# A change to a kernel

A Trainium2 kernel in raw Bass. Each change is traced through the code before it is run; then its result is given, and at the end why.

## The inputs

From the reference program:

~~~python
kernel_name = 'mk_rec_standalone_d1_rec_r8_a6f00c'
_drawn_inputs = setup_inputs
def setup_inputs(seed: int=0):
    np.random.seed(seed)
    _w = jnp.asarray
    def _rec_inputs():
        import jax
        import jax.numpy as jnp
        _rk = jax.random.key(seed)
        r_sequence_ids = jax.random.randint(jax.random.fold_in(_rk, 1), (1024, 200), 35, 109962, jnp.int32)
        return r_sequence_ids
    r_sequence_ids = _rec_inputs()
    def _L0_rec_setup():
        import jax, jax.numpy as jnp
        import numpy as np
        N_ITEMS = 12500
        HIDDEN = 512
        BATCH = 64
        SEQ = 200
        key = jax.random.key(seed)
        k1, k2, k3 = jax.random.split(key, 3)
        sequence_ids = jax.random.randint(k1, (BATCH, SEQ), 0, 13750, dtype=jnp.int64 if jax.config.jax_enable_x64 else jnp.int32)
        emb_table = jax.random.normal(k2, (N_ITEMS, HIDDEN), dtype=jnp.float32) * 0.02
        proj_w = jax.random.normal(k3, (HIDDEN, N_ITEMS), dtype=jnp.float32) * 0.02
        proj_b = jnp.zeros((N_ITEMS,), dtype=jnp.float32)
        return {'sequence_ids': sequence_ids, 'emb_table': emb_table, 'proj_w': proj_w, 'proj_b': proj_b}
    _L0_rec_all = _L0_rec_setup()
    _L0_rec_in = {k: v for k, v in _L0_rec_all.items() if k in ('emb_table', 'proj_w', 'proj_b')}
    del _L0_rec_all
    return {'r_sequence_ids': r_sequence_ids, 'L0_rec_emb_table': _L0_rec_in['emb_table'], 'L0_rec_proj_w': _L0_rec_in['proj_w'], 'L0_rec_proj_b': _L0_rec_in['proj_b']}
def setup_inputs(seed=0):
    import zlib
    import numpy as np
    out = dict(_drawn_inputs(seed))
    spreads = {'L0_rec_proj_b': (0.0, 0.1)}
    factors = {'L0_rec_emb_table': 2.918, 'L0_rec_proj_w': 2.914}
    for name, (base, spread) in spreads.items():
        noise = np.random.default_rng([zlib.crc32(name.encode()), seed]).standard_normal(out[name].shape)
        drawn = base * np.exp(spread * noise) if base else spread * noise
        out[name] = jnp.asarray(drawn.astype(out[name].dtype))
    for name, factor in factors.items():
        out[name] = (out[name] * factor).astype(out[name].dtype)
    return out
~~~

## The kernel

This version passes the check below.

~~~python
import concourse.bass as bass
from concourse import mybir
from contextlib import ExitStack
def mean_embedding_projection(nc, ids, table, proj, bias, out, FAST=36,
                              JOIN=(0, 5, 10, 15, 20, 24, 29, 33)):
    F32, F32R, BF16 = mybir.dt.float32, mybir.dt.float32r, mybir.dt.bfloat16
    I32, U32 = mybir.dt.int32, mybir.dt.uint32
    ALU, ACT, AX = mybir.AluOpType, mybir.ActivationFunctionType, mybir.AxisListType
    P = 128
    USERS, SEQ = ids.shape
    ITEMS, HID = table.shape
    TILES = USERS // P
    K = HID // P
    TOP = 8
    BW = 500
    NB = ITEMS // BW
    CH = 4
    BACK = 2
    TURNS = TOP // BACK
    LISTED = -(-FAST // TOP) * TOP
    PARTS = FAST // CH
    CHUNKS = PARTS * TILES
    SORT_AT = (2, 3, 4, 5, 6)
    BLOCKS = JOIN[-1] + NB
    RAW, SPLIT, BIAS, STAGE, ROWS, LISTS = 2, 4, 3, 2, 4, 2
    POOL_TILES = 4
    BANKS = 6
    LEAD_W = 5
    LEAD_BIAS = 2
    PART_AT = (0, 32, 64)
    BIAS_ROWS = PART_AT[-1] + NB
    LEAD_LOW = SPLIT - 1
    HIGH_AFTER, LOW_AFTER, BIAS_AFTER = (5, 7), (4, 6), (2, 3)
    MORE = -(-(SEQ - FAST) // TOP)
    AGAIN = LISTED - FAST
    KEY_OPS = 4
    SORT_OPS = KEY_OPS + 2 * (LISTED // TOP)
    assert NB <= PART_AT[1] and BIAS_ROWS <= P
    assert len(SORT_AT) == LISTED // TOP and CH == 4 and PARTS >= 3 and NB * BW == ITEMS and PARTS * CH == FAST and TOP % CH == 0 and PARTS * POOL_TILES % ROWS == 0
    assert len(JOIN) == TILES and JOIN[0] == 0 and TILES % POOL_TILES == 0 and POOL_TILES % LISTS == 0
    def tiles(q):
        here = [t for t in range(TILES) if JOIN[t] <= q < JOIN[t] + NB]
        return here[0], len(here)
    def after_block(q):
        return sum(tiles(x)[1] for x in range(q + 1))
    most_tiles = max(tiles(q)[1] for q in range(BLOCKS))
    def due(q):
        def step(c):
            t, j = divmod(c, PARTS)
            return max(0, JOIN[t - 1] - 2 - (j + 1) * (JOIN[t - 1] - JOIN[t]) // PARTS)
        return [c for c in range(PARTS, CHUNKS) if step(c) == q]
    assert sorted(sum(map(due, range(BLOCKS)), [])) == list(range(PARTS, CHUNKS))
    def gathered(c):
        return CH * (c // ROWS + 1)
    w_view = proj.rearrange("(k p) n -> p k n", p=P)
    out_view = out.rearrange("(m p) n -> p m n", p=P)
    ids_view = ids.rearrange("(m p) s -> p m s", p=P)
    bias_view = bias.rearrange("(b n) -> b n", n=BW)
    ctx = ExitStack()
    with ctx:
        def sb(name, shape, dt):
            return ctx.enter_context(nc.sbuf_tensor(name, shape, dt))
        def sem(name):
            return ctx.enter_context(nc.semaphore(name))
        ids_sb = sb("ids_sb", [P, TILES, SEQ], I32)
        shift = sb("shift", [P, SEQ], F32)
        key = sb("key", [P, SEQ], F32)
        top = sb("top", [P, LISTED], F32)
        index = sb("index", [P, LISTS, LISTED], U32)
        count = sb("count", [P, TILES], F32)
        count1 = sb("count1", [P, TILES], F32)
        inv_count = sb("inv_count", [P, TILES], F32)
        limit = sb("limit", [P, MORE], I32)
        over = sb("over", [P, TILES, MORE], F32)
        ones = sb("ones", [P, 1], F32)
        zero = sb("zero", [P, 1], F32)
        hit = sb("hit", [1, TILES, MORE], F32)
        rounds_f = sb("rounds_f", [1, 2 * TILES], F32)
        need = sb("need", [1, 2 * TILES], I32)
        rows = sb("rows", [P, ROWS, CH, HID], F32)
        sums = sb("sums", [P, CH, HID], F32)
        total = sb("total", [P, HID], F32)
        mean = sb("mean", [P, HID], F32)
        ident = sb("ident", [P, P], F32)
        mean_hi = sb("mean_hi", [P, TILES, K * P], F32R)
        mean_lo = sb("mean_lo", [P, TILES, K * P], F32R)
        fb_key = sb("fb_key", [P, SEQ + AGAIN], F32)
        fb_top = sb("fb_top", [P, TOP], F32)
        fb_index = sb("fb_index", [P, TOP], U32)
        fb_rows = sb("fb_rows", [P, BACK + 1, HID], F32)
        w_raw = sb("w_raw", [P, RAW, K, BW], F32)
        w_hi = sb("w_hi", [P, SPLIT, K, BW], F32R)
        w_lo = sb("w_lo", [P, SPLIT, K, BW], F32R)
        bias_raw = sb("bias_raw", [BIAS_ROWS, BW], F32)
        bias_parts = sb("bias_parts", [BIAS_ROWS, BW], BF16)
        pick = sb("pick", [BIAS_ROWS, NB], BF16)
        bias_sb = sb("bias_sb", [P, BIAS, BW], F32)
        stage = sb("stage", [P, STAGE, most_tiles, BW], F32)
        valid = stage[:, 0].rearrange("p m n -> p (m n)")[:, 0:TILES * SEQ].rearrange("p (t s) -> p t s", t=TILES)
        acc = ctx.enter_context(nc.psum_tensor("acc", [P, BANKS, 512], F32))
        turned = ctx.enter_context(nc.psum_tensor("turned", [P, K * P], F32))
        overs = turned[0:1]
        spread = ctx.enter_context(nc.psum_tensor("spread", [P, 512], F32))
        s_ids0 = sem("first_ids_loaded")
        s_ids = sem("ids_loaded")
        s_const = sem("constants_set")
        s_ident = sem("identity_built")
        s_sort = sem("sort_steps")
        s_index = sem("index_ready")
        s_count = sem("count_steps")
        s_overs = sem("overs_summed")
        s_need = sem("needs_ready")
        s_zeroed = sem("chunks_zeroed")
        s_rows = [sem(f"rows_gathered{i}") for i in range(ROWS)]
        s_summed = sem("chunks_summed")
        s_folded = sem("sums_folded")
        s_mean = sem("means_ready")
        s_turned = sem("means_turned")
        s_mean_hi = sem("mean_hi_ready")
        s_mean_lo = sem("mean_lo_ready")
        s_fb = [sem(f"branch_steps{t}") for t in range(TILES)]
        s_fb_go = sem("branch_index_ready")
        s_fb_rows = sem("branch_rows_gathered")
        s_pool_passed = sem("pool_passed")
        s_dve_passed = sem("dve_passed")
        s_raw = [sem(f"w_loaded{i}") for i in range(RAW)]
        s_bias_zero = sem("bias_rows_zeroed")
        s_bias_raw = sem("bias_loaded")
        s_bias_hi = sem("bias_high_ready")
        s_bias_parts = sem("bias_split_steps")
        s_pick = sem("pick_steps")
        s_spread = sem("bias_spread")
        s_bias = sem("bias_ready")
        s_w_hi = sem("w_hi_ready")
        s_w_lo = sem("w_lo_ready")
        s_product = sem("products_done")
        s_moved = sem("banks_freed")
        s_stored = [sem(f"stored{i}") for i in range(STAGE)]
        block = ctx.enter_context(nc.Block())
        def further(engine, t):
            return (engine.value_load(need[0:1, bass.ds(t + TILES, 1)], min_val=0, max_val=MORE),
                    engine.value_load(need[0:1, bass.ds(t, 1)], min_val=0, max_val=MORE * TILES))
        @block.sync
        def _(sp):
            def load_w(q):
                if q >= RAW:
                    sp.wait_ge(s_w_lo, q - RAW + 1)
                sp.dma_start(w_raw[:, q % RAW], w_view[:, :, bass.ts(q % NB, BW)]).then_inc(s_raw[q % RAW], 16)
            sp.dma_start(ids_sb[:, 0], ids_view[:, 0]).then_inc(s_ids0, 16)
            sp.dma_start(ids_sb[:, 1:], ids_view[:, 1:]).then_inc(s_ids, 16)
            sp.wait_ge(s_bias_zero, 1)
            for at in PART_AT:
                sp.dma_start(bias_raw[at:at + NB], bias_view).then_inc(s_bias_raw, 16)
            for q in range(LEAD_W):
                load_w(q)
            for q in range(BLOCKS):
                if q + LEAD_W < BLOCKS:
                    load_w(q + LEAD_W)
                first, n = tiles(q)
                sp.wait_ge(s_moved, BANKS + after_block(q))
                sp.dma_start(out_view[:, first:first + n, bass.ts(q % NB, BW)],
                             stage[:, q % STAGE, 0:n]).then_inc(s_stored[q % STAGE], 16)
            for i in range(STAGE):
                sp.wait_ge(s_stored[i], 16 * len(range(i, BLOCKS, STAGE)))
        @block.gpsimd
        def _(pool):
            def alone():
                pool.sem_inc(s_pool_passed, 1)
            pool.memset(ident[:], 0.0).then_inc(s_ident, 1)
            pool.wait_ge(s_ident, 1)
            pool.affine_select(out=ident[:], in_=ident[:], compare_op=ALU.not_equal, fill=1.0, base=0,
                               pattern=[[-1, P]], channel_multiplier=1).then_inc(s_ident, 1)
            pool.iota(limit[:], pattern=[[TOP, MORE]], base=FAST, channel_multiplier=0).then_inc(s_ident, 1)
            def gather(dst, column):
                return pool.indirect_dma_start(
                    out=dst, out_offset=None, in_=table,
                    in_offset=bass.IndirectOffsetOnAxis(ap=column, axis=0),
                    bounds_check=ITEMS - 1, oob_is_err=False)
            with pool.Fori(0, TILES // POOL_TILES) as i:
                for tt in range(POOL_TILES):
                    t = POOL_TILES * i + tt
                    for j in range(PARTS):
                        buf = (PARTS * tt + j) % ROWS
                        if CH * j % TOP == 0:
                            pool.wait_ge(s_index, LISTED // TOP * t + (CH * j // TOP + 1))
                        pool.wait_ge(s_zeroed, PARTS * t + (j + 1))
                        alone()
                        for c in range(CH):
                            gather(rows[:, buf, c, :], index[:, tt % LISTS, CH * j + c:CH * j + c + 1]).then_inc(
                                s_rows[buf], 16)
                    pool.wait_ge(s_need, 1)
                    rounds, rounds_before = further(pool, t)
                    with pool.If(rounds > 0):
                        with pool.Fori(0, rounds) as r:
                            for turn in range(TURNS):
                                pool.wait_ge(s_fb_go, TURNS * (rounds_before + r) + (turn + 1))
                                alone()
                                for c in range(BACK):
                                    gather(fb_rows[:, c, :], fb_index[:, BACK * turn + c:BACK * turn + c + 1]).then_inc(
                                        s_fb_rows, 16)
        @block.scalar
        def _(act):
            def clear(c):
                if c >= ROWS:
                    act.wait_ge(s_summed, c - ROWS + 1)
                nc.scalar.activation(rows[:, c % ROWS].rearrange("p c d -> p (c d)"),
                                     zero[:, 0:1].to_broadcast([P, CH * HID]), ACT.Copy).then_inc(s_zeroed, 1)
            def w_high(q):
                if q >= SPLIT:
                    act.wait_ge(s_product, after_block(q - SPLIT))
                act.wait_ge(s_raw[q % RAW], 16 * (q // RAW + 1))
                nc.scalar.activation(w_hi[:, q % SPLIT], w_raw[:, q % RAW], ACT.Copy).then_inc(s_w_hi, 1)
            def mean_high(t):
                act.wait_ge(s_turned, t + 1)
                nc.scalar.activation(mean_hi[:, t], turned[:], ACT.Copy).then_inc(s_mean_hi, 1)
            def bias_copy(q):
                act.wait_ge(s_spread, q + 1)
                if q >= BIAS:
                    act.wait_ge(s_moved, BANKS + after_block(q - BIAS))
                nc.scalar.activation(bias_sb[:, q % BIAS], spread[:, 0:BW], ACT.Copy).then_inc(s_bias, 1)
            act.wait_ge(s_const, 1)
            for c in range(ROWS):
                clear(c)
            act.wait_ge(s_bias_raw, 16 * len(PART_AT))
            nc.scalar.activation(bias_parts[:], bias_raw[:], ACT.Copy).then_inc(s_bias_hi, 1)
            for q in range(RAW):
                w_high(q)
            for c in range(PARTS):
                clear(c + ROWS)
                if c in BIAS_AFTER:
                    bias_copy(BIAS_AFTER.index(c))
                if c in HIGH_AFTER:
                    w_high(RAW + HIGH_AFTER.index(c))
            mean_high(0)
            for q in range(BLOCKS):
                if q + LEAD_BIAS < BLOCKS:
                    bias_copy(q + LEAD_BIAS)
                for c in due(q):
                    if c + ROWS < CHUNKS:
                        clear(c + ROWS)
                if q + SPLIT < BLOCKS:
                    w_high(q + SPLIT)
                if q + 2 in JOIN:
                    mean_high(JOIN.index(q + 2))
        @block.vector
        def _(dve):
            def alone():
                dve.sem_inc(s_dve_passed, 1)
            def keys(dst, t, step, at):
                dve.tensor_scalar(shift[:], ids_sb[:, t], 0.0, float(ITEMS), ALU.is_lt, ALU.mult).then_inc(step, 1)
                dve.wait_ge(step, at + 1)
                dve.tensor_tensor(dst, shift[:], ids_sb[:, t], ALU.add).then_inc(step, 1)
                dve.wait_ge(step, at + 2)
                dve.tensor_scalar(dst, dst, 0.0, -1.0, ALU.max, ALU.mult).then_inc(step, 1)
                dve.wait_ge(step, at + 3)
                dve.tensor_scalar(dst, dst, float(ITEMS), 0.0, ALU.add, ALU.max).then_inc(step, 1)
                dve.wait_ge(step, at + 4)
            def sort(t, rounds=range(LISTED // TOP)):
                at = SORT_OPS * t
                if 0 in rounds:
                    keys(key[:], t, s_sort, at)
                for r in rounds:
                    eight = top[:, TOP * r:TOP * (r + 1)]
                    dve.max(eight, key[:]).then_inc(s_sort, 1)
                    dve.wait_ge(s_sort, at + KEY_OPS + 2 * r + 1)
                    dve.tensor_scalar(index[:, t % LISTS, TOP * r:TOP * (r + 1)], eight, -1.0, float(ITEMS),
                                      ALU.mult, ALU.add).then_inc(s_index, 1)
                    dve.match_replace(key[:], eight, key[:], -1.0).then_inc(s_sort, 1)
                    dve.wait_ge(s_sort, at + KEY_OPS + 2 * r + 2)
            def add_chunk(c):
                t, j = divmod(c, PARTS)
                if j == 0:
                    return
                if j == 1:
                    dve.wait_ge(s_rows[(c - 1) % ROWS], 16 * gathered(c - 1))
                else:
                    dve.wait_ge(s_summed, c)
                dve.wait_ge(s_rows[c % ROWS], 16 * gathered(c))
                dve.tensor_tensor(sums[:], rows[:, (c - 1) % ROWS] if j == 1 else sums[:], rows[:, c % ROWS],
                                  ALU.add).then_inc(s_summed, 2 if j == 1 else 1)
                if j == PARTS - 1:
                    half = CH // 2
                    dve.wait_ge(s_summed, c + 1)
                    dve.tensor_tensor(sums[:, 0:half], sums[:, 0:half], sums[:, half:], ALU.add).then_inc(s_folded, 1)
                    dve.wait_ge(s_folded, 2 * t + 1)
                    dve.tensor_tensor(total[:], sums[:, 0], sums[:, 1], ALU.add).then_inc(s_folded, 1)
            def mean_of(t):
                dve.wait_ge(s_folded, 2 * (t + 1))
                rounds, rounds_before = further(dve, t)
                with dve.If(rounds > 0):
                    keys(fb_key[:, 0:SEQ], t, s_fb[t], 0)
                    at = KEY_OPS
                    for r in range(LISTED // TOP):
                        dve.max(fb_top[:], fb_key[:, 0:SEQ]).then_inc(s_fb[t], 1)
                        dve.wait_ge(s_fb[t], at + 2 * r + 1)
                        dve.match_replace(fb_key[:, 0:SEQ], fb_top[:], fb_key[:, 0:SEQ], -1.0).then_inc(s_fb[t], 1)
                        dve.wait_ge(s_fb[t], at + 2 * r + 2)
                    at += 2 * (LISTED // TOP) + 1
                    dve.tensor_copy(fb_key[:, SEQ:], fb_top[:, TOP - AGAIN:]).then_inc(s_fb[t], 1)
                    dve.wait_ge(s_fb[t], at)
                    per_round = 2 * TURNS + 2
                    with dve.Fori(0, rounds) as r:
                        step = per_round * r + at
                        dve.max(fb_top[:], fb_key[:]).then_inc(s_fb[t], 1)
                        dve.wait_ge(s_fb[t], step + 1)
                        alone()
                        dve.match_replace(fb_key[:], fb_top[:], fb_key[:], -1.0).then_inc(s_fb[t], 1)
                        dve.tensor_scalar(fb_index[:], fb_top[:], -1.0, float(ITEMS), ALU.mult, ALU.add)
                        for turn in range(TURNS):
                            dve.memset(fb_rows[:, 0:BACK, :], 0.0).then_inc(s_fb_go, 1)
                            done = TURNS * (rounds_before + r) + (turn + 1)
                            dve.wait_ge(s_fb_rows, 16 * BACK * done)
                            dve.tensor_reduce(fb_rows[:, BACK, :],
                                              fb_rows[:, 0:BACK, :].rearrange("p c d -> p d c"),
                                              AX.X, ALU.add).then_inc(s_fb[t], 1)
                            dve.wait_ge(s_fb[t], step + (2 + 2 * turn + 1))
                            dve.tensor_tensor(total[:], total[:], fb_rows[:, BACK, :], ALU.add).then_inc(s_fb[t], 1)
                            dve.wait_ge(s_fb[t], step + (2 + 2 * turn + 2))
                            alone()
                dve.tensor_scalar(mean[:], total[:], inv_count[:, t:t + 1], None, ALU.mult).then_inc(s_mean, 1)
            def mean_low(t):
                dve.wait_ge(s_mean_hi, t + 1)
                dve.tensor_tensor(mean_lo[:, t], turned[:], mean_hi[:, t].bitcast(F32), ALU.subtract).then_inc(
                    s_mean_lo, 1)
            def w_low(q):
                dve.wait_ge(s_w_hi, q + 1)
                dve.tensor_tensor(w_lo[:, q % SPLIT], w_raw[:, q % RAW], w_hi[:, q % SPLIT].bitcast(F32),
                                  ALU.subtract).then_inc(s_w_lo, 1)
            def move_out(q):
                first, n = tiles(q)
                dve.wait_ge(s_bias, q + 1)
                if q >= STAGE:
                    dve.wait_ge(s_stored[q % STAGE], 16 * (q // STAGE))
                for r in range(after_block(q) - n, after_block(q)):
                    m = r - (after_block(q) - n)
                    dve.wait_ge(s_product, r + 1)
                    dve.tensor_tensor(stage[:, q % STAGE, m], acc[:, r % BANKS, 0:BW],
                                      bias_sb[:, q % BIAS], ALU.add).then_inc(s_moved, 1)
            dve.memset(zero[:], 0.0).then_inc(s_const, 1)
            dve.memset(bias_raw[:], 0.0).then_inc(s_bias_zero, 1)
            dve.memset(ones[:], 1.0).then_inc(s_moved, BANKS)
            dve.wait_ge(s_ids0, 16)
            sort(0)
            dve.wait_ge(s_ids, 16)
            dve.tensor_scalar(valid, ids_sb[:], float(ITEMS), None, ALU.is_lt).then_inc(s_count, 1)
            dve.wait_ge(s_count, 1)
            dve.tensor_reduce(count[:], valid, AX.X, ALU.add).then_inc(s_count, 1)
            dve.wait_ge(s_count, 2)
            dve.wait_ge(s_ident, 3)
            dve.tensor_tensor(over[:], count[:].rearrange("p (t o) -> p t o", o=1).to_broadcast([P, TILES, MORE]),
                              limit[:].rearrange("p (o r) -> p o r", o=1).to_broadcast([P, TILES, MORE]),
                              ALU.is_gt).then_inc(s_count, 1)
            dve.tensor_scalar(count1[:], count[:], 1.0, None, ALU.max).then_inc(s_count, 1)
            dve.wait_ge(s_count, 4)
            dve.reciprocal(inv_count[:], count1[:]).then_inc(s_count, 1)
            dve.wait_ge(s_ident, 2)
            low, lowest = (slice(at, at + NB) for at in PART_AT[1:])
            dve.tensor_tensor(pick[:], ident[0:BIAS_ROWS, 0:NB], ident[0:BIAS_ROWS, low], ALU.add).then_inc(s_pick, 1)
            dve.wait_ge(s_pick, 1)
            dve.tensor_tensor(pick[:], pick[:], ident[0:BIAS_ROWS, lowest], ALU.add).then_inc(s_pick, 1)
            dve.wait_ge(s_bias_hi, 1)
            dve.tensor_tensor(bias_parts[low], bias_raw[low], bias_parts[low], ALU.subtract)
            dve.tensor_tensor(bias_raw[lowest], bias_raw[lowest], bias_parts[lowest], ALU.subtract).then_inc(s_bias_parts, 1)
            dve.wait_ge(s_bias_parts, 1)
            dve.tensor_copy(bias_parts[lowest], bias_raw[lowest]).then_inc(s_bias_parts, 1)
            dve.wait_ge(s_bias_parts, 2)
            dve.tensor_tensor(bias_parts[lowest], bias_raw[lowest], bias_parts[lowest], ALU.subtract).then_inc(
                s_bias_parts, 1)
            for c in range(PARTS):
                add_chunk(c)
                if c == 2:
                    sort(1)
                if c == 3:
                    dve.wait_ge(s_count, 5)
                    dve.wait_ge(s_overs, 1)
                    dve.tensor_scalar(hit[:].rearrange("o t r -> o (t r)"), overs[0:1, 0:TILES * MORE], 1.0, None,
                                      ALU.min).then_inc(s_count, 1)
                    dve.wait_ge(s_count, 6)
                    dve.memset(rounds_f[:, 0:1], 0.0)
                    for t in range(1, TILES):
                        dve.tensor_reduce(rounds_f[:, t:t + 1], hit[:, 0:t].rearrange("o t r -> o (t r)"), AX.X, ALU.add)
                    dve.tensor_reduce(rounds_f[:, TILES:], hit[:], AX.X, ALU.add).then_inc(s_count, 1)
                    dve.wait_ge(s_count, 7)
                    dve.tensor_copy(need[:], rounds_f[:]).then_inc(s_need, 1)
                    dve.wait_ge(s_need, 1)
                if c in LOW_AFTER:
                    w_low(LOW_AFTER.index(c))
            mean_of(0)
            mean_low(0)
            for q in range(len(LOW_AFTER), LEAD_LOW):
                w_low(q)
            for q in range(BLOCKS):
                for c in due(q):
                    add_chunk(c)
                    if c // PARTS + 1 < TILES:
                        sort(c // PARTS + 1, [r for r in range(LISTED // TOP) if c % PARTS == SORT_AT[r]])
                if q + 2 in JOIN:
                    mean_of(JOIN.index(q + 2))
                if q + LEAD_LOW < BLOCKS:
                    w_low(q + LEAD_LOW)
                move_out(q)
                if q + 2 in JOIN:
                    mean_low(JOIN.index(q + 2))
        @block.tensor
        def _(pe):
            def turn(t):
                pe.wait_ge(s_mean, t + 1)
                if t:
                    pe.wait_ge(s_mean_lo, t)
                for k in range(K):
                    last = nc.tensor.transpose(turned[:, k * P:(k + 1) * P], mean[:, k * P:(k + 1) * P], ident[:])
                last.then_inc(s_turned, 1)
            def spread_bias(q, j):
                if q:
                    pe.wait_ge(s_bias, j + q)
                block = (j + q) % NB
                nc.tensor.matmul(spread[:, 0:BW], pick[:, bass.ds(block, 1)].to_broadcast([BIAS_ROWS, P]), bias_parts[:],
                                 start=True, stop=True).then_inc(s_spread, 1)
            def products(q, j):
                first, n = tiles(q)
                if q + LEAD_BIAS < BLOCKS:
                    spread_bias(q + LEAD_BIAS, j)
                pe.wait_ge(s_w_lo, j + (q + 1))
                buf = (j + q) % SPLIT
                for m in range(n):
                    r = j * n + (after_block(q) - n + m)
                    pe.wait_ge(s_moved, r + 1)
                    bank = acc[:, bass.ds(r % BANKS, 1), 0:BW].rearrange("p o n -> p (o n)")
                    for k in range(K):
                        hi, lo = (x[:, first + m, k * P:(k + 1) * P] for x in (mean_hi, mean_lo))
                        high, low = (x[:, bass.ds(buf, 1), k].rearrange("p o n -> p (o n)") for x in (w_hi, w_lo))
                        nc.tensor.matmul(bank, hi, high, start=k == 0, stop=False)
                        nc.tensor.matmul(bank, hi, low, start=False, stop=False)
                        last = nc.tensor.matmul(bank, lo, high, start=False, stop=k == K - 1)
                    last.then_inc(s_product, 1)
            pe.wait_ge(s_count, 3)
            pe.wait_ge(s_moved, BANKS)
            nc.tensor.matmul(overs[0:1, 0:TILES * MORE], ones[:], over[:].rearrange("p t r -> p (t r)"),
                             start=True, stop=True).then_inc(s_overs, 1)
            pe.wait_ge(s_pick, 2)
            pe.wait_ge(s_bias_parts, 3)
            for q in range(LEAD_BIAS):
                spread_bias(q, 0)
            pe.wait_ge(s_ident, 2)
            turn(0)
            q = 0
            while q < BLOCKS:
                first, n = tiles(q)
                pe.wait_ge(s_mean_lo, first + n)
                if q + 1 in JOIN:
                    turn(JOIN.index(q + 1))
                run = 1
                while q + run < BLOCKS and tiles(q + run) == (first, n) and q + run + 1 not in JOIN \
                        and q + run != BLOCKS - LEAD_BIAS:
                    run += 1
                if run > 1:
                    with pe.Fori(0, run) as j:
                        products(q, j)
                else:
                    products(q, 0)
                q += run
_INS = ["r_sequence_ids", "L0_rec_emb_table", "L0_rec_proj_w", "L0_rec_proj_b"]
def kernel(**inputs):
    import numpy as _np
    import concourse.bacc as _bacc
    from concourse import mybir as _mybir
    from concourse.bass_utils import run_bass_kernel_spmd as _run
    nc = _bacc.Bacc("TRN2", target_bir_lowering=False, num_devices=1)
    arrays, args = {}, []
    for name in _INS:
        a = _np.ascontiguousarray(inputs[name])
        arrays[f"in_{name}_dram"] = a
        args.append(nc.dram_tensor(f"in_{name}_dram", a.shape, _mybir.dt.from_np(a.dtype), kind="ExternalInput").ap())
    shape = (arrays["in_r_sequence_ids_dram"].shape[0], arrays["in_L0_rec_proj_w_dram"].shape[1])
    args.append(nc.dram_tensor("out_0_dram", shape, _mybir.dt.float32, kind="ExternalOutput").ap())
    mean_embedding_projection(nc, *args)
    r = _run(nc, [arrays], core_ids=[0])
    return r.results[0]["out_0_dram"]
~~~

## The check

Each version is built for the chip and then run in the instruction-level simulator with its race detector on. The run must end, and the outputs must be finite and agree with the reference within bounds. A version can fail by a data race, a semaphore race, a deadlock, NaN or inf, wrong values, a read of memory that it has not written, or a refusal by the build. The simulator fills memory that was never written with NaN and refuses most reads of bytes that still belong to an earlier tile.

## Change 1, to the kernel above

~~~diff
--- before.py
+++ after.py
@@ -21,11 +21,12 @@
     PARTS = FAST // CH
     CHUNKS = PARTS * TILES
     SORT_AT = (2, 3, 4, 5, 6)
-    BLOCKS = JOIN[-1] + NB
+    CATCH = 2
+    BLOCKS = JOIN[-1] - CATCH + NB
     RAW, SPLIT, BIAS, STAGE, ROWS, LISTS = 2, 4, 3, 2, 4, 2
     POOL_TILES = 4
     BANKS = 6
-    LEAD_W = 5
+    LEAD_W = SPLIT + RAW - 1
     LEAD_BIAS = 2
     PART_AT = (0, 32, 64)
     BIAS_ROWS = PART_AT[-1] + NB
@@ -37,12 +38,23 @@
     SORT_OPS = KEY_OPS + 2 * (LISTED // TOP)
     assert NB <= PART_AT[1] and BIAS_ROWS <= P
     assert len(SORT_AT) == LISTED // TOP and CH == 4 and PARTS >= 3 and NB * BW == ITEMS and PARTS * CH == FAST and TOP % CH == 0 and PARTS * POOL_TILES % ROWS == 0
-    assert len(JOIN) == TILES and JOIN[0] == 0 and TILES % POOL_TILES == 0 and POOL_TILES % LISTS == 0
+    assert len(JOIN) == TILES and JOIN[0] == 0 and min(y - x for x, y in zip(JOIN, JOIN[1:])) > CATCH and TILES % POOL_TILES == 0 and POOL_TILES % LISTS == 0
     def tiles(q):
-        here = [t for t in range(TILES) if JOIN[t] <= q < JOIN[t] + NB]
+        here = [t for t in range(TILES) if JOIN[t] <= q < (JOIN[t] - CATCH if t else 0) + NB]
         return here[0], len(here)
-    def after_block(q):
-        return sum(tiles(x)[1] for x in range(q + 1))
+    items, own = [], []
+    for q in range(BLOCKS):
+        if q in JOIN[1:]:
+            items += [(b, JOIN.index(q), 1) for b in range(q - CATCH, q)]
+        own.append(len(items))
+        items.append((q, *tiles(q)))
+    ITEMS_OF = [range(own[q - 1] + 1 if q else 0, own[q] + 1) for q in range(BLOCKS)]
+    def after_item(i):
+        return sum(n for _, _, n in items[:i + 1])
+    def last_use(b):
+        return max((i for i, item in enumerate(items) if item[0] == b), default=-1)
+    def freed_by(i, behind):
+        return [b for b in range(behind - 1, BLOCKS) if last_use(b - behind) == i]
     most_tiles = max(tiles(q)[1] for q in range(BLOCKS))
     def due(q):
         def step(c):
@@ -153,15 +165,14 @@
                 sp.dma_start(bias_raw[at:at + NB], bias_view).then_inc(s_bias_raw, 16)
             for q in range(LEAD_W):
                 load_w(q)
-            for q in range(BLOCKS):
-                if q + LEAD_W < BLOCKS:
-                    load_w(q + LEAD_W)
-                first, n = tiles(q)
-                sp.wait_ge(s_moved, BANKS + after_block(q))
+            for i, (q, first, n) in enumerate(items):
+                for b in freed_by(i - 1, SPLIT + RAW):
+                    load_w(b)
+                sp.wait_ge(s_moved, BANKS + after_item(i))
                 sp.dma_start(out_view[:, first:first + n, bass.ts(q % NB, BW)],
-                             stage[:, q % STAGE, 0:n]).then_inc(s_stored[q % STAGE], 16)
+                             stage[:, i % STAGE, 0:n]).then_inc(s_stored[i % STAGE], 16)
             for i in range(STAGE):
-                sp.wait_ge(s_stored[i], 16 * len(range(i, BLOCKS, STAGE)))
+                sp.wait_ge(s_stored[i], 16 * len(range(i, len(items), STAGE)))
         @block.gpsimd
         def _(pool):
             def alone():
@@ -207,7 +218,7 @@
                                      zero[:, 0:1].to_broadcast([P, CH * HID]), ACT.Copy).then_inc(s_zeroed, 1)
             def w_high(q):
                 if q >= SPLIT:
-                    act.wait_ge(s_product, after_block(q - SPLIT))
+                    act.wait_ge(s_product, after_item(last_use(q - SPLIT)))
                 act.wait_ge(s_raw[q % RAW], 16 * (q // RAW + 1))
                 nc.scalar.activation(w_hi[:, q % SPLIT], w_raw[:, q % RAW], ACT.Copy).then_inc(s_w_hi, 1)
             def mean_high(t):
@@ -216,7 +227,7 @@
             def bias_copy(q):
                 act.wait_ge(s_spread, q + 1)
                 if q >= BIAS:
-                    act.wait_ge(s_moved, BANKS + after_block(q - BIAS))
+                    act.wait_ge(s_moved, BANKS + after_item(last_use(q - BIAS)))
                 nc.scalar.activation(bias_sb[:, q % BIAS], spread[:, 0:BW], ACT.Copy).then_inc(s_bias, 1)
             act.wait_ge(s_const, 1)
             for c in range(ROWS):
@@ -233,13 +244,14 @@
                     w_high(RAW + HIGH_AFTER.index(c))
             mean_high(0)
             for q in range(BLOCKS):
-                if q + LEAD_BIAS < BLOCKS:
-                    bias_copy(q + LEAD_BIAS)
                 for c in due(q):
                     if c + ROWS < CHUNKS:
                         clear(c + ROWS)
-                if q + SPLIT < BLOCKS:
-                    w_high(q + SPLIT)
+                for i in ITEMS_OF[q]:
+                    if i == own[q] and q + LEAD_BIAS < BLOCKS:
+                        bias_copy(q + LEAD_BIAS)
+                    for b in freed_by(i, SPLIT):
+                        w_high(b)
                 if q + 2 in JOIN:
                     mean_high(JOIN.index(q + 2))
         @block.vector
@@ -267,25 +279,7 @@
                                       ALU.mult, ALU.add).then_inc(s_index, 1)
                     dve.match_replace(key[:], eight, key[:], -1.0).then_inc(s_sort, 1)
                     dve.wait_ge(s_sort, at + KEY_OPS + 2 * r + 2)
-            def add_chunk(c):
-                t, j = divmod(c, PARTS)
-                if j == 0:
-                    return
-                if j == 1:
-                    dve.wait_ge(s_rows[(c - 1) % ROWS], 16 * gathered(c - 1))
-                else:
-                    dve.wait_ge(s_summed, c)
-                dve.wait_ge(s_rows[c % ROWS], 16 * gathered(c))
-                dve.tensor_tensor(sums[:], rows[:, (c - 1) % ROWS] if j == 1 else sums[:], rows[:, c % ROWS],
-                                  ALU.add).then_inc(s_summed, 2 if j == 1 else 1)
-                if j == PARTS - 1:
-                    half = CH // 2
-                    dve.wait_ge(s_summed, c + 1)
-                    dve.tensor_tensor(sums[:, 0:half], sums[:, 0:half], sums[:, half:], ALU.add).then_inc(s_folded, 1)
-                    dve.wait_ge(s_folded, 2 * t + 1)
-                    dve.tensor_tensor(total[:], sums[:, 0], sums[:, 1], ALU.add).then_inc(s_folded, 1)
-            def mean_of(t):
-                dve.wait_ge(s_folded, 2 * (t + 1))
+            def add_further(t):
                 rounds, rounds_before = further(dve, t)
                 with dve.If(rounds > 0):
                     keys(fb_key[:, 0:SEQ], t, s_fb[t], 0)
@@ -314,9 +308,30 @@
                                               fb_rows[:, 0:BACK, :].rearrange("p c d -> p d c"),
                                               AX.X, ALU.add).then_inc(s_fb[t], 1)
                             dve.wait_ge(s_fb[t], step + (2 + 2 * turn + 1))
-                            dve.tensor_tensor(total[:], total[:], fb_rows[:, BACK, :], ALU.add).then_inc(s_fb[t], 1)
+                            dve.tensor_tensor(sums[:, 0, :], sums[:, 0, :], fb_rows[:, BACK, :], ALU.add).then_inc(s_fb[t], 1)
                             dve.wait_ge(s_fb[t], step + (2 + 2 * turn + 2))
                             alone()
+            def add_chunk(c):
+                t, j = divmod(c, PARTS)
+                if j == 0:
+                    return
+                if j == 1:
+                    dve.wait_ge(s_rows[(c - 1) % ROWS], 16 * gathered(c - 1))
+                else:
+                    dve.wait_ge(s_summed, c)
+                if j == PARTS - 1:
+                    add_further(t)
+                dve.wait_ge(s_rows[c % ROWS], 16 * gathered(c))
+                dve.tensor_tensor(sums[:], rows[:, (c - 1) % ROWS] if j == 1 else sums[:], rows[:, c % ROWS],
+                                  ALU.add).then_inc(s_summed, 2 if j == 1 else 1)
+                if j == PARTS - 1:
+                    half = CH // 2
+                    dve.wait_ge(s_summed, c + 1)
+                    dve.tensor_tensor(sums[:, 0:half], sums[:, 0:half], sums[:, half:], ALU.add).then_inc(s_folded, 1)
+                    dve.wait_ge(s_folded, 2 * t + 1)
+                    dve.tensor_tensor(total[:], sums[:, 0], sums[:, 1], ALU.add).then_inc(s_folded, 1)
+            def mean_of(t):
+                dve.wait_ge(s_folded, 2 * (t + 1))
                 dve.tensor_scalar(mean[:], total[:], inv_count[:, t:t + 1], None, ALU.mult).then_inc(s_mean, 1)
             def mean_low(t):
                 dve.wait_ge(s_mean_hi, t + 1)
@@ -326,15 +341,15 @@
                 dve.wait_ge(s_w_hi, q + 1)
                 dve.tensor_tensor(w_lo[:, q % SPLIT], w_raw[:, q % RAW], w_hi[:, q % SPLIT].bitcast(F32),
                                   ALU.subtract).then_inc(s_w_lo, 1)
-            def move_out(q):
-                first, n = tiles(q)
+            def move_out(i):
+                q, _, n = items[i]
                 dve.wait_ge(s_bias, q + 1)
-                if q >= STAGE:
-                    dve.wait_ge(s_stored[q % STAGE], 16 * (q // STAGE))
-                for r in range(after_block(q) - n, after_block(q)):
-                    m = r - (after_block(q) - n)
+                if i >= STAGE:
+                    dve.wait_ge(s_stored[i % STAGE], 16 * (i // STAGE))
+                for m in range(n):
+                    r = after_item(i) - n + m
                     dve.wait_ge(s_product, r + 1)
-                    dve.tensor_tensor(stage[:, q % STAGE, m], acc[:, r % BANKS, 0:BW],
+                    dve.tensor_tensor(stage[:, i % STAGE, m], acc[:, r % BANKS, 0:BW],
                                       bias_sb[:, q % BIAS], ALU.add).then_inc(s_moved, 1)
             dve.memset(zero[:], 0.0).then_inc(s_const, 1)
             dve.memset(bias_raw[:], 0.0).then_inc(s_bias_zero, 1)
@@ -396,9 +411,10 @@
                         sort(c // PARTS + 1, [r for r in range(LISTED // TOP) if c % PARTS == SORT_AT[r]])
                 if q + 2 in JOIN:
                     mean_of(JOIN.index(q + 2))
-                if q + LEAD_LOW < BLOCKS:
-                    w_low(q + LEAD_LOW)
-                move_out(q)
+                for i in ITEMS_OF[q]:
+                    for b in freed_by(i - 1, SPLIT):
+                        w_low(b)
+                    move_out(i)
                 if q + 2 in JOIN:
                     mean_low(JOIN.index(q + 2))
         @block.tensor
@@ -416,14 +432,14 @@
                 block = (j + q) % NB
                 nc.tensor.matmul(spread[:, 0:BW], pick[:, bass.ds(block, 1)].to_broadcast([BIAS_ROWS, P]), bias_parts[:],
                                  start=True, stop=True).then_inc(s_spread, 1)
-            def products(q, j):
-                first, n = tiles(q)
-                if q + LEAD_BIAS < BLOCKS:
+            def products(i, j):
+                q, first, n = items[i]
+                if i == own[q] and q + LEAD_BIAS < BLOCKS:
                     spread_bias(q + LEAD_BIAS, j)
                 pe.wait_ge(s_w_lo, j + (q + 1))
                 buf = (j + q) % SPLIT
                 for m in range(n):
-                    r = j * n + (after_block(q) - n + m)
+                    r = j * n + (after_item(i) - n + m)
                     pe.wait_ge(s_moved, r + 1)
                     bank = acc[:, bass.ds(r % BANKS, 1), 0:BW].rearrange("p o n -> p (o n)")
                     for k in range(K):
@@ -449,15 +465,17 @@
                 pe.wait_ge(s_mean_lo, first + n)
                 if q + 1 in JOIN:
                     turn(JOIN.index(q + 1))
+                for i in ITEMS_OF[q][:-1]:
+                    products(i, 0)
                 run = 1
                 while q + run < BLOCKS and tiles(q + run) == (first, n) and q + run + 1 not in JOIN \
                         and q + run != BLOCKS - LEAD_BIAS:
                     run += 1
                 if run > 1:
                     with pe.Fori(0, run) as j:
-                        products(q, j)
+                        products(own[q], j)
                 else:
-                    products(q, 0)
+                    products(own[q], 0)
                 q += run
 _INS = ["r_sequence_ids", "L0_rec_emb_table", "L0_rec_proj_w", "L0_rec_proj_b"]
 def kernel(**inputs):
~~~

### Trace

1. The diff, in order.
   - Constants: `CATCH = 2`, `BLOCKS = 33-2+25 = 56`, `LEAD_W = 4+2-1 = 5` (same value).
   - `tiles`, `items`, `own`, `ITEMS_OF`, `after_item`, `last_use`, `freed_by`: new schedule tables.
   - SP: loads and stores per item, touching `stage`, `s_stored`, `s_moved`, `s_raw`.
   - ACT: `w_high` and `bias_copy` waits, clears moved ahead of `bias_copy`.
   - DVE: `add_further` now runs before the last chunk's add and writes `sums[:, 0, :]`. `w_low` and `move_out` go per item.
   - PE: `products` takes an item, and catch items run before the own item.

2. Coverage of the output. Tile 0 takes own blocks 0..24. Tile t takes JOIN[t]..JOIN[t]+22, plus catch blocks JOIN[t]-2 and JOIN[t]-1: 25 consecutive blocks, distinct modulo 25. Tile 7 covers 31..55, so BLOCKS=56 fits. There are 56+14=70 items and 200 products. The largest n is 6 at q=24 (tiles 0..5), so `stage` keeps 6 rows and `valid` still fits (1600 of 3000 elements).

3. First items: indices 0..4 are blocks 0..4, 5 is (3, tile 1), 6 is (4, tile 1), 7 is block 5 with two tiles. So last_use(2)=2, last_use(3)=5, last_use(4)=6, last_use(5)=7, and it rises with the block.

4. Are blocks skipped or doubled at the start? `freed_by(-1, 4)` gives b=3, because last_use(-1) is the default -1; DVE has done w_low 0, 1 in the chunk loop and 2 before the main loop. ACT has done w_high 0..3, and `freed_by(0, 4)` gives 4. SP has loaded 0..4; `freed_by(-1, 6)` gives 5, and `freed_by(0, 6)` gives 6. At the end block 55 is `w_high` after last_use(51), before item 69. All counts follow block order, so `s_w_hi`, `s_w_lo` and `s_raw` values keep their meaning.

5. Is a weight slot overwritten before its catch use? Slot 3 holds block 3 and next block 7. `w_high(7)` waits `s_product` for after_item(5), the catch product. `w_low(7)` waits `s_w_hi` 8, hence the same product. The raw slot of block b is reloaded after `s_w_lo` b-1, which covers its reader, block b-2. `w_hi` and `w_lo` are protected.

6. Bias slots, three of them. `bias_copy(6)` replaces block 3 and waits `s_moved` for item 5. `bias_copy(7)` waits for last_use(4)=6. Item 5 reads bias 3 and item 6 bias 4, both still present. `spread_bias(q)` waits for copy q-1 before rewriting the single PSUM bank. Memory is ordered.

7. Those waits reach forward: ACT in step 4 waits for a move that DVE makes in step 5. Is that a cycle? DVE item 4 needs bias 4 (copied in ACT step 2), and no w_low falls before it, since nothing has last_use 3. PE item 4 does `spread_bias(6)`, waiting for bias 5, copied in ACT step 3. PE item 5 needs `s_mean_lo` 2, given at the end of DVE step 3 after ACT's `mean_high(1)` at the end of step 3; `turn(1)` is first in PE step 4 and waits only for the mean. Before `move_out(5)`, freed_by(4,4) is empty. That part completes.

8. The same step also has chunk work. The floor division of a negative number rounds away from zero, so step = JOIN[t-1]-2+ceil(len*(j+1)/9). For t=2: j0 at 4; j1, j2 at 5; j3, j4 at 6; j5, j6 at 7; j7, j8 at 8. ACT step 4 does `clear(22)`, which waits `s_summed` 19, given by `add_chunk(19)` in DVE step 5. That chunk needs rows cleared for 19, from c=15 at ACT step 2; chunk 20 needs c=16, step 3. So DVE passes its due chunks, releases `clear(22)`, then moves item 5 and releases `bias_copy(6)`.

9. For the four-block gap after 20: j0, j1 at 19; j2, j3 at 20; j4, j5 at 21; j6..j8 at 22. DVE step 20 needs clears 47, 48, issued from chunks 43, 44, due at 18. ACT step 18 clears wait for sums of tile 4's last chunks, which precede DVE's `mean_low` in step 18. The gap 29 to 33 has the same offsets. No catch step requires a clear from behind the blocked `bias_copy`.

10. At step J itself: ACT does `w_high(J+2)`, `w_high(J+3)`, `bias_copy(J+2)`, `w_high(J+4)`; DVE does move a, w_low(J+2), move b, w_low(J+3), move own. Each w_low needs a product of the item before, whose banks need only earlier moves. SP loads J+4 and J+5 after the catch items and waits for w_low(J+2) and w_low(J+3), which DVE makes before the next move. The chain runs forward.

11. PE loops. A run keeps (first, n) equal, and a join changes n or first: at 33 tile 2 leaves and tile 7 joins, so first goes 2 to 3. Hence no catch item lies inside a `Fori`, and `r = j*n + (after_item(i) - n + m)` remains contiguous. The run also stops before a `turn` step and before block 54, where bias spreading ends. Catch items use j=0 and buf=q%4.

12. Stage buffers: `move_out(i)` waits `16*(i//2)` on slot i%2, which is exactly its earlier stores, and SP issues the next store of the slot only after the moves behind that wait. The final waits are 35 stores per slot. The Trainium skill's DMA page warns against two in-flight DMAs sharing a semaphore; here the earlier store on a slot is complete before the next can be issued.

13. Fallback rounds. `wait_ge(s_summed, c)` stands before `add_further(t)`, so the sum of chunks 0..7 is written before `sums[:, 0, :]` is read. Each fallback add is followed by `step + (2 + 2 * turn + 2)`, so the final chunk add sees it. The VectorE page warns that same-engine read-after-write is unsafe without a semaphore; both edges have one. If no round is needed, `sums` is already settled. Folding later adds channel 0 once, so the value is right.

14. Can Pool fail to reach the fallback? It must issue chunk 8's gathers first, needing clear of that chunk, which waits for chunk 4's sum, already made; `s_index` is also complete. DVE then waits `s_rows` for chunk 8 after the fallback, with separate semaphores. For t=0, `need` is ready after c==3, before c==8. `total` is now written only by the fold, and `mean_of` waits `s_folded` 2(t+1).

15. New operands are an SBUF-only add and ordinary slices; allocations do not grow. The riskiest access is the overwrite of bias and weight slots held for catch items, closed by `after_item(last_use(...))`; the riskiest wait, `bias_copy(J+1)`, is met because DVE's due chunks rely only on earlier clears. No fault is found, so a pass is forecast.

Verdict before the run: it passes the check (chance of passing: 90 in 100).

### Result

The version passed the check.

## Why change 1 passed

A near version deadlocked:

~~~text
DeadlockException: Deadlock detected!
simulate(): machine quiescent with 9 timeline(s) still parked — deadlock:
  Core 0: ACT waits for DVE, DVE waits for ACT.
  The program has branches, so an instruction said to be still to come may never run.
  Core 0: ACT is stuck at I-1409 (Activation, kernel.py:231): banks_freed (Sem144) is 12 and must be >= 13. DVE I-2341 (TensorTensor, kernel.py:352) would add 1, but comes 2 instructions after I-2337, where DVE is stuck; 193 more instructions would add to it.
[cut]
~~~

From that version to this one:

~~~diff
--- before.py
+++ after.py
@@ -245,10 +245,10 @@
             mean_high(0)
             for q in range(BLOCKS):
-                if q + LEAD_BIAS < BLOCKS:
-                    bias_copy(q + LEAD_BIAS)
                 for c in due(q):
                     if c + ROWS < CHUNKS:
                         clear(c + ROWS)
                 for i in ITEMS_OF[q]:
+                    if i == own[q] and q + LEAD_BIAS < BLOCKS:
+                        bias_copy(q + LEAD_BIAS)
                     for b in freed_by(i, SPLIT):
                         w_high(b)
~~~

The tightest place is the ACT order in a join step. `items` puts blocks 3 and 4 for tile 1 at indices 5 and 6, ahead of block 5 at index 7. So `bias_copy(7)`, issued in ACT step 5, waits for `BANKS + after_item(last_use(4))` = 6 + 7 = 13. On DVE, `freed_by(5, SPLIT)` puts `w_low(7)` before `move_out(6)`, and it waits for `w_high(7)`.

The near version issued `bias_copy` at the top of the step, ahead of the item loop that holds `w_high(7)`. Its message fits: banks_freed is 12, so items 0 to 5 had moved, and ACT needed 13. DVE stood just before the move that would add 1. Its wait is cut from the message, but is likely `w_low(7)` at `dve.wait_ge(s_w_hi, q + 1)`, since item 5 had already moved and that step's chunks come before it.

`if i == own[q] and q + LEAD_BIAS < BLOCKS:` inside the item loop keeps `w_high(7)` and `w_high(8)` ahead of `bias_copy(7)`. The rule comes from the code and the message: each engine's stream is in order, so a wait must not stand before the instruction that its own release needs.

On a chip. No chip run of this version is shown, and a pass in the simulator leaves that open.

The trace in hindsight. The forecast was right. Step 10 decided it: its ACT order `w_high(J+2)`, `w_high(J+3)`, `bias_copy(J+2)` against DVE's move a, `w_low(J+2)`, move b is the order that the near version broke, and step 6 gives the target, last_use(4)=6. Step 7's "waits only for the mean" leaves out `pe.wait_ge(s_mean_lo, t)` in `turn(1)`, which is already met because PE step 4 has waited for `s_mean_lo` 1. Step 15 weighs incompletely: it names `bias_copy(J+1)` as the riskiest wait, while the near version's message, 12 against 13, points to `bias_copy(J+2)`. The pass settles the checker's view of the catch items, the moved clears and the `Fori` runs; it does not by itself show that the fallback branch ran.

To carry over. When work items are inserted into a step shared by several in-order engines, check for each wait moved or retargeted to a later item that everything its releasing engine needs first stands ahead of that wait on the waiting engine.
